# A change to a kernel

A Trainium2 kernel in Tile. Each change is traced through the code before it is run; then its result is given, and at the end why.

## The kernel

This version passes the check below.

~~~python
from collections import deque
from contextlib import ExitStack
import concourse.bass as bass
import concourse.tile as tile
from concourse import bass_isa, mybir
from concourse._compat import with_exitstack
F32 = mybir.dt.float32
I32 = mybir.dt.int32
U8 = mybir.dt.uint8
U16 = mybir.dt.uint16
BF16 = mybir.dt.bfloat16
AF = mybir.ActivationFunctionType
ALU = mybir.AluOpType
AX = mybir.AxisListType
PSUM = bass.MemoryType.PSUM
DRAM = bass.MemoryType.DRAM
P = 128
D = 256
H = 128
LA = 2
CH = 512
ALPHA = 0.01
BETA = 1.0 - ALPHA
LN_EPS = 1e-5
COS_EPS = 1e-4
TINY = 1e-37
MAGIC = 1597463007.0
@with_exitstack
def gnn_stack(ctx: ExitStack, tc: tile.TileContext, a: dict, N: int, out: bass.AP):
    nc = tc.nc
    NT = (N + P - 1) // P
    NP = NT * P
    NB = (NP + CH - 1) // CH
    LASTP = N - (NT - 1) * P
    assert LASTP == P - 1
    def bw(b):
        return min(CH, NP - b * CH)
    def tiles_of(b):
        return range(4 * b, min(4 * b + 4, NT))
    const = ctx.enter_context(tc.tile_pool(name="const", bufs=1))
    big = ctx.enter_context(tc.tile_pool(name="big", bufs=1))
    wts = ctx.enter_context(tc.tile_pool(name="wts", bufs=1))
    cols = ctx.enter_context(tc.tile_pool(name="cols", bufs=2))
    mpool = ctx.enter_context(tc.tile_pool(name="mpool", bufs=2))
    work = ctx.enter_context(tc.tile_pool(name="work", bufs=2))
    dram = ctx.enter_context(tc.tile_pool(name="dram", bufs=1, space=DRAM))
    ps_o = ctx.enter_context(tc.tile_pool(name="ps_o", bufs=5, space=PSUM))
    ps_b = ctx.enter_context(tc.tile_pool(name="ps_b", bufs=3, space=PSUM))
    def bank(name):
        return ps_b.tile([P, CH], F32, tag="pb", name=name)
    engines = mybir.EngineType
    start = tc.manual_schedule(
        engines={engines.PE, engines.Activation, engines.DVE, engines.Pool}
    )
    start.__enter__()
    ones = const.tile([P, P], F32, name="ones")
    nc.vector.memset(ones, 1.0)
    turned = bank("turned")
    for _ in range(8):
        nc.tensor.matmul(turned[:, :P], ones, ones, start=True, stop=True)
    count = const.tile([P, P], F32, name="count")
    nc.vector.memset(count[:, 0:1], 1.0)
    n = 1
    while n < P:
        nc.vector.tensor_scalar(
            count[:, n : 2 * n], count[:, :n], float(n), None, ALU.add
        )
        n *= 2
    part = const.tile([P, P], F32, name="part")
    nc.vector.memset(part, 1.0 / (4 * P))
    for k in range(4):
        nc.tensor.matmul(turned[:, :P], count, part, start=(k == 0), stop=(k == 3))
    ident = const.tile([P, P], F32, name="ident")
    nc.vector.tensor_tensor(ident, turned[:, :P], count, ALU.is_equal)
    V = [
        [big.tile([P, D + 1], F32, name=f"v{i}_{t}") for t in range(NT)]
        for i in range(2)
    ]
    FT = [big.tile([P, 2, CH], F32, name=f"ft{g}") for g in range(NB)]
    mask_d = [dram.tile([P, NT * bw(b)], U8, name=f"mask_d{b}") for b in range(NB)]
    s_d = [dram.tile([1, bw(b)], F32, name=f"s_d{b}") for b in range(NB)]
    a_d = {k: dram.tile([1, 4 * P], F32, name=f"a_d{k}") for k in ("1", "3a", "3b", "3c")}
    t_d = {
        k: [dram.tile([P, 4 * H + 1], F32, name=f"t{k}_d{p}") for p in range(NT // 2)]
        for k in ("0", "2")
    }
    x_d = {
        k: [dram.tile([P, D], F32, name=f"x{k}_d{t}") for t in range(NT)]
        for k in ("2", "3c")
    }
    def load(name, shape, src, pool=wts, tag=None):
        t = pool.tile(shape, F32, tag=tag or name, name=name)
        nc.sync.dma_start(t, src)
        return t
    def load_w(name, pool=wts, tag=None):
        src = a[name].rearrange("(h p) n -> p h n", p=P)
        return load("w_" + name, [P, 2, a[name].shape[1]], src, pool, tag)
    w = {}
    def rsqrt(dst, v, n):
        g = cols.tile([P, n], I32, tag="rs_g", name="rs_g")
        nc.vector.tensor_scalar(g, v.bitcast(I32), -0.5, MAGIC, ALU.mult, ALU.add)
        y = g.bitcast(F32)
        vh = cols.tile([P, n], F32, tag="rs_v", name="rs_v")
        nc.vector.tensor_scalar(vh, v, -0.5, None, ALU.mult)
        for k in range(3):
            q = cols.tile([P, n], F32, tag="rs_q", name="rs_q")
            nc.vector.tensor_tensor(q, y, y, ALU.mult)
            nc.vector.tensor_tensor(q, q, vh, ALU.mult)
            z = dst if k == 2 else cols.tile([P, n], F32, tag="rs_y", name="rs_y")
            nc.vector.scalar_tensor_tensor(z, q, 1.5, y, ALU.add, ALU.mult)
            y = z
    def times(wt, v):
        pr = bank("pr")
        for f in range(2):
            for h in range(2):
                nc.tensor.matmul(
                    pr[:, 2 * f : 2 * f + 2],
                    wt[:, h, f * P : (f + 1) * P],
                    v[:, 2 * h : 2 * h + 2],
                    start=(h == 0),
                    stop=(h == 1),
                )
        return pr[:, :4]
    def gat_rows(key, wt, v):
        c = wts.tile([P, 4], F32, tag="wa", name="wa")
        nc.scalar.copy(
            c.rearrange("p (i f) -> p f i", i=2),
            times(wt, v).rearrange("p (f i) -> p f i", i=2),
        )
        yield
        pr = bank("prt")
        nc.tensor.transpose(pr[:4, :P], c, ident)
        rt = wts.tile([4, P], F32, tag="rt", name="rt")
        nc.scalar.copy(rt, pr[:4, :P])
        nc.sync.dma_start(a_d[key].rearrange("o (c n) -> (o c) n", n=P), rt)
        tag = {"3b": "row_1", "3c": "row_3a"}.get(key, "row_" + key)
        r = wts.tile([P, 2, D], F32, tag=tag, name="row_" + key)
        nc.sync.dma_start(
            r.rearrange("p i n -> p (i n)"),
            a_d[key].rearrange("o n -> (o n)").partition_broadcast(P),
        )
        w["row_" + key] = r
    def load_a(key):
        return load("a_" + key, [P, 4], a["a_" + key])
    def setup1():
        w["1"] = load_w("l1_w")
        wt = load_w("l1_wt", wts, "scratch0")
        v = load_a("1")
        yield
        yield from gat_rows("1", wt, v)
    def setup2():
        wq = load_w("l2_wq", wts, "scratch1")
        wk = load_w("l2_wk", wts, "scratch2")
        bq = load("bq", [P, 2], a["l2_bq"])
        w["v"] = load_w("l2_wvt")
        bv = wts.tile([P, D], F32, tag="bv", name="bv")
        nc.sync.dma_start(bv, a["l2_bv"].partition_broadcast(P))
        w["bv"] = bv
        yield
        pg = bank("pg")
        for f in range(2):
            for h in range(2):
                nc.tensor.matmul(
                    pg[:, f * D : (f + 1) * D],
                    wq[:, h, f * P : (f + 1) * P],
                    wk[:, h, :],
                    start=(h == 0),
                    stop=(h == 1),
                )
        G = wts.tile([P, 2, D], F32, tag="G", name="G")
        nc.scalar.copy(G.rearrange("p s d -> p (s d)"), pg)
        yield
        pu = bank("pu")
        for f in range(2):
            for h in range(2):
                nc.tensor.matmul(
                    pu[:, f : f + 1],
                    wk[:, h, f * P : (f + 1) * P],
                    bq[:, h : h + 1],
                    start=(h == 0),
                    stop=(h == 1),
                )
        u = wts.tile([P, 2], F32, tag="u", name="u")
        nc.scalar.copy(u, pu[:, :2])
        w["G"], w["u"] = G, u
    def setup3a():
        w0t = load_w("l3_w0t", wts, "scratch1")
        w1 = load_w("l3_w1", wts, "scratch2")
        w1t = load_w("l3_w1t", wts, "scratch0")
        v = load_a("3a")
        yield
        pw = bank("pw")
        for f in range(2):
            for h in range(2):
                nc.tensor.matmul(
                    pw[:, f * D : (f + 1) * D],
                    w0t[:, h, f * P : (f + 1) * P],
                    w1[:, h, :],
                    start=(h == 0),
                    stop=(h == 1),
                )
        w01 = wts.tile([P, 2, D], F32, tag="w01", name="w01")
        nc.scalar.copy(w01.rearrange("p s d -> p (s d)"), pw)
        w["3a"] = w01
        yield
        c = wts.tile([P, 4], F32, tag="w1a", name="w1a")
        nc.scalar.copy(c, times(w1t, v))
        yield
        yield from gat_rows("3a", w0t, c)
    def setup3(key, n, tag):
        w[key] = load_w(f"l3_w{n}", wts, tag)
        wt = load_w(f"l3_w{n}t", wts, "scratch1")
        v = load_a(key)
        yield
        yield from gat_rows(key, wt, v)
    def setups():
        for g in (setup1(), setup2(), setup3a()):
            yield from g
            yield
    xTs = {}
    def load_xT(g):
        wd = bw(g)
        xT = work.tile([P, 2, CH], F32, tag="x4k", name="xT", bufs=2)
        src = a["xT"].rearrange("(h p) n -> p h n", p=P)
        if g == 0:
            for q, c in ((nc.scalar, 0), (nc.sync, D)):
                q.dma_start(xT[:, :, c : c + D], src[:, :, c : c + D])
        else:
            nc.sync.dma_start(xT[:, :, :wd], src[:, :, g * CH : g * CH + wd])
        xTs[g] = xT
    def load_x(g):
        for t in tiles_of(g):
            nc.sync.dma_start(V[0][t][:, :D], a["x"][t * P : (t + 1) * P, :])
    def prep0(g):
        wd = bw(g)
        xT = xTs[g]
        ts_ = tiles_of(g)
        ss = cols.tile([P, 2, 4], F32, tag="ss", name="ss")
        if len(ts_) < 4:
            nc.vector.memset(ss, 1.0)
        qks = []
        def squares(k):
            for i in range(2):
                s = qks[k][:, i * H : (i + 1) * H]
                c = ss[:, i, k : k + 1]
                jk = work.tile([P, H], F32, tag=f"sq{i}", name=f"sq{i}", bufs=1)
                if g < 2 and i == 1:
                    nc.vector.tensor_tensor_reduce(
                        jk, s, s, 1.0, 0.0, ALU.mult, ALU.add, c
                    )
                else:
                    nc.scalar.activation(jk, s, AF.Square, accum_out=c)
        for k, t in enumerate(ts_):
            pm = bank("pqk")
            for h in range(2):
                nc.tensor.matmul(
                    pm[:, : 2 * H],
                    xT[:, h, k * P : (k + 1) * P],
                    w["qk"][:, h, :],
                    start=(h == 0),
                    stop=(h == 1),
                )
            tag, bufs = ("y", 6) if g % 2 else ("qk", 4)
            qk = work.tile([P, 2 * H], F32, tag=tag, name="qk", bufs=bufs)
            if g in (1, 2):
                nc.scalar.copy(qk, pm[:, : 2 * H])
            else:
                nc.vector.tensor_copy(qk, pm[:, : 2 * H])
            qks.append(qk)
            if g == 0:
                squares(k)
        yield
        if g > 0:
            for k in range(len(ts_)):
                squares(k)
            yield
        sf = ss.rearrange("p i k -> p (i k)")
        nc.vector.tensor_scalar(sf, sf, COS_EPS * COS_EPS, None, ALU.max)
        rn = cols.tile([P, 8], F32, tag="rn", name="rn")
        rsqrt(rn, sf, 8)
        if g == 1:
            yield
        for k in range(len(ts_)):
            for i in (1, 0):
                s = qks[k][:, i * H : (i + 1) * H]
                c = rn[:, 4 * i + k : 4 * i + k + 1]
                if i == 0:
                    nc.scalar.mul(s, s, c)
                else:
                    nc.vector.tensor_scalar(s, s, c, None, ALU.mult)
        yield
        for i in (1, 0):
            pt = bank("pqkT")
            for k, t in enumerate(ts_):
                s = qks[k][:, i * H : (i + 1) * H]
                nc.tensor.transpose(pt[:, k * P : (k + 1) * P], s, ident)
            if i == 1 and g == 0:
                nc.vector.tensor_copy(FT[g][:, i, :wd], pt[:, :wd])
            else:
                nc.scalar.copy(FT[g][:, i, :wd], pt[:, :wd])
    masks = {}
    def new_mask(b):
        return mpool.tile([P, NT * CH], U8, tag="mask", name="mask")
    def mask(b, j, n=1):
        wd = bw(b)
        return masks[b][:, j * wd : (j + n) * wd]
    def fetch_mask(b):
        m = new_mask(b)
        nc.sync.dma_start(m[:, : NT * bw(b)], mask_d[b])
        return m
    adj_sum = {}
    stages = {}
    adj_order = deque((b, j) for b in range(NB) for j in range(0, NT, 2))
    def load_adj():
        if not adj_order:
            return
        b, j = adj_order.popleft()
        wd = bw(b)
        st = work.tile([P, 2 * CH], I32, tag="stage", name="stage", bufs=3)
        src = a["adj_a"][b] if wd == CH else a["adj_z"]
        nc.sync.dma_start(st[:, : 2 * wd], src[:, j * wd : (j + 2) * wd])
        stages[b, j] = st
    def take_adj(b, j):
        wd = bw(b)
        st = stages.pop((b, j))[:, : 2 * wd]
        if b == 0 and j < 8:
            nc.vector.tensor_scalar(mask(b, j, 2), st, 0, None, ALU.is_gt)
        else:
            t_ = work.tile([P, 2 * CH], BF16, tag="a", name="pos", bufs=3)
            nc.scalar.activation(t_[:, : 2 * wd], st, AF.Relu)
            nc.scalar.activation(mask(b, j, 2), t_[:, : 2 * wd], AF.Sign)
        if j == 0:
            acc = work.tile([P, CH], I32, tag="u", name="acc", bufs=2)
            adj_sum[b] = acc[:, :wd]
            nc.vector.tensor_tensor(adj_sum[b], st[:, :wd], st[:, wd:], ALU.add)
        else:
            acc = adj_sum[b]
            for h in range(2):
                nc.vector.tensor_tensor(
                    acc, acc, st[:, h * wd : (h + 1) * wd], ALU.add
                )
    anyadj = {}
    def sum_adj(b):
        wd = bw(b)
        acc = adj_sum.pop(b)
        af = work.tile([P, CH], F32, tag="e", name="af", bufs=5)
        nc.vector.tensor_copy(af[:, :wd], acc)
        n = len(tiles_of(b))
        pa = bank("pasum")
        for k in range(n):
            nc.tensor.transpose(
                pa[:, k * P : (k + 1) * P], af[:, k * P : (k + 1) * P], ident
            )
        am = cols.tile([P, 4], F32, tag="am0", name="am0")
        nc.vector.tensor_reduce(
            am[:, :n], pa[:, :wd].rearrange("p (k q) -> p k q", q=P), AX.X, ALU.add
        )
        nc.vector.tensor_scalar(am[:, :n], am[:, :n], 0.0, 0.5, ALU.is_gt, ALU.mult)
        anyadj[b] = am
    def masked(b, j, t_):
        wd = bw(b)
        e = work.tile([P, CH], F32, tag="e", name="e", bufs=5)
        nc.vector.scalar_tensor_tensor(
            e[:, :wd], t_[:, :wd], 0.0, mask(b, j), ALU.add, ALU.mult
        )
        return e
    def weights0(b, j):
        wd = bw(b)
        if j % 2 == 0:
            take_adj(b, j)
            load_adj()
        ps = bank("ps")
        nc.tensor.matmul(
            ps[:, :wd],
            FT[j // 4][:, 0, (j % 4) * P : (j % 4 + 1) * P],
            FT[b][:, 1, :wd],
            start=True,
            stop=True,
        )
        t_ = work.tile([P, CH], F32, tag="a", name="ex", bufs=3)
        nc.scalar.activation(t_[:, :wd], ps[:, :wd], AF.Exp)
        return masked(b, j, t_)
    gq = {}
    def block2(b):
        wd = bw(b)
        g = work.tile([P, 2, CH], F32, tag="x4k", name="gT", bufs=2)
        for o in range(2):
            pm = bank("pgq")
            for h in range(2):
                nc.tensor.matmul(
                    pm[:, :wd],
                    w["G"][:, h, o * P : (o + 1) * P],
                    FT[b][:, h, :wd],
                    start=(h == 0),
                    stop=(h == 1),
                )
            nc.scalar.activation(
                g[:, o, :wd], pm[:, :wd], AF.Identity, bias=w["u"][:, o : o + 1]
            )
            yield
        gm = cols.tile([P, 2], F32, tag="gm", name="gm")
        nc.vector.tensor_reduce(
            gm, g[:, :, :wd], AX.X, ALU.max, apply_absolute_value=True
        )
        nc.vector.tensor_tensor(gm, gm, gm, ALU.mult)
        g1 = cols.tile([P, 1], F32, tag="g1", name="g1")
        nc.vector.tensor_tensor(g1, gm[:, 0:1], gm[:, 1:2], ALU.add)
        yield
        pn = bank("pn")
        nc.tensor.matmul(pn[:, :1], ones, g1, start=True, stop=True)
        yield
        n2 = cols.tile([P, 1], F32, tag="n2", name="n2")
        nc.vector.tensor_scalar(n2, pn[:, :1], TINY, None, ALU.max)
        off = cols.tile([P, 1], F32, tag="off", name="off")
        rsqrt(off, n2, 1)
        nc.vector.tensor_tensor(off, off, n2, ALU.mult)
        nc.vector.tensor_scalar(off, off, -1.0, 80.0, ALU.mult, ALU.add)
        nc.vector.tensor_scalar(off, off, 0.0, None, ALU.min)
        gq[b] = g, off
    def weights2(b, j):
        wd = bw(b)
        g, off = gq[b]
        ps = bank("ps")
        for h in range(2):
            nc.tensor.matmul(
                ps[:, :wd],
                FT[j // 4][:, h, (j % 4) * P : (j % 4 + 1) * P],
                g[:, h, :wd],
                start=(h == 0),
                stop=(h == 1),
            )
        t_ = work.tile([P, CH], F32, tag="a", name="ex", bufs=3)
        nc.scalar.activation(
            t_[:, :wd], ps[:, :wd], AF.Exp, bias=off, scale=1.0 / D**0.5
        )
        return masked(b, j, t_)
    class Gat:
        def __init__(self, key):
            self.row = w["row_" + key]
            self.sd = cols.tile([P, 2, NT], F32, tag="sd", name="sd")
            self.th = cols.tile([P, NT], F32, tag="th", name="th")
            self.rh = cols.tile([P, NT], F32, tag="rh", name="rh")
            self.nrh = cols.tile([P, NT], F32, tag="nrh", name="nrh")
            self.u = {}
        def scores(self, t, x):
            for i in range(2):
                jk = work.tile([P, D], F32, tag="ejunk", name="ejunk", bufs=2)
                nc.vector.tensor_tensor_reduce(
                    jk,
                    x,
                    self.row[:, i, :],
                    1.0,
                    0.0,
                    ALU.mult,
                    ALU.add,
                    self.sd[:, i, t : t + 1],
                )
        def shift(self, n):
            mx = cols.tile([P, 2], F32, tag="mx", name="mx")
            nc.vector.tensor_reduce(mx, self.sd[:, :, :n], AX.X, ALU.max)
            am = cols.tile([P, 2], F32, tag="am", name="am")
            nc.gpsimd.partition_all_reduce(am, mx, P, bass_isa.ReduceOp.max)
            self.nd = cols.tile([P, 1], F32, tag="nd", name="nd")
            self.nc = cols.tile([P, 1], F32, tag="ncs", name="ncs")
            self.ub = cols.tile([P, 1], F32, tag="ub", name="ub")
            nc.vector.tensor_scalar(self.nd, am[:, 1:2], -BETA, None, ALU.mult)
            nc.vector.tensor_tensor(self.nc, am[:, 0:1], am[:, 1:2], ALU.add)
            nc.vector.tensor_scalar(
                self.nc, self.nc, -BETA, 60.0, ALU.mult, ALU.add
            )
            nc.vector.tensor_scalar(self.nc, self.nc, 0.0, None, ALU.min)
            nc.vector.tensor_tensor(self.ub, self.nc, self.nd, ALU.subtract)
        def keys(self, lo, hi):
            d = self.sd[:, 1, lo:hi]
            nc.scalar.activation(self.th[:, lo:hi], d, AF.Exp, bias=self.nd)
            nc.scalar.activation(
                self.rh[:, lo:hi], d, AF.Exp, bias=self.nc, scale=ALPHA
            )
            nc.vector.tensor_scalar(
                self.nrh[:, lo:hi], self.rh[:, lo:hi], -1.0, None, ALU.mult
            )
        def rows(self, b):
            n = len(tiles_of(b))
            pr = bank("psr")
            nc.tensor.transpose(pr[:n, :P], self.sd[:, 0, 4 * b : 4 * b + n], ident)
            r = cols.tile([4, P], F32, tag="srow", name="srow")
            nc.scalar.copy(r[:n], pr[:n, :P])
            nc.sync.dma_start(s_d[b].rearrange("o (k p) -> (o k) p", p=P), r[:n])
        def block(self, b):
            wd = bw(b)
            u = work.tile([P, CH], F32, tag="u", name="u", bufs=2)
            nc.sync.dma_start(
                u[:, :wd], s_d[b].rearrange("o n -> (o n)").partition_broadcast(P)
            )
            for _ in range(6):
                yield
            nc.scalar.activation(
                u[:, :wd], u[:, :wd], AF.Exp, bias=self.ub, scale=BETA
            )
            self.u[b] = u
        def weights(self, b, j):
            wd = bw(b)
            t_ = work.tile([P, CH], F32, tag="a", name="re", bufs=3)
            nc.scalar.activation(
                t_[:, :wd],
                self.u[b][:, :wd],
                AF.Relu,
                bias=self.nrh[:, j : j + 1],
                scale=self.th[:, j : j + 1],
            )
            e = work.tile([P, CH], F32, tag="e", name="e", bufs=5)
            nc.vector.scalar_tensor_tensor(
                e[:, :wd],
                t_[:, :wd],
                self.rh[:, j : j + 1],
                mask(b, j),
                ALU.add,
                ALU.mult,
            )
            return e
    def strassen(L, b):
        return L.key == "2" or (L.key == "0" and 0 < b < NB - 1)
    def combine(key, p, v):
        b1, b2 = v[2 * p], v[2 * p + 1]
        b11, b12, b21, b22 = b1[:, H:D], b1[:, :H], b2[:, H:D], b2[:, :H]
        t = work.tile([P, 4 * H + 1], F32, tag="x4k", name="tsum", bufs=2)
        t1, t2, t3, t4 = (t[:, c : c + H] for c in (0, H + 1, 2 * H + 1, 3 * H + 1))
        nc.gpsimd.memset(t[:, H : H + 1], 1.0)
        nc.vector.tensor_tensor(t1, b12, b11, ALU.subtract)
        nc.vector.tensor_tensor(t2, b22, t1, ALU.subtract)
        nc.vector.tensor_tensor(t3, b22, b12, ALU.subtract)
        nc.vector.tensor_tensor(t4, t2, b21, ALU.subtract)
        nc.sync.dma_start(t_d[key][p], t)
    tsums = {}
    def fetch_tsum(key, b, p):
        t = work.tile([P, 4 * H + 1], F32, tag="tsum", name="tsums", bufs=3)
        nc.sync.dma_start(t, t_d[key][p])
        tsums[b, p] = t
    def sums(b, e1, e2):
        hw = bw(b) // 2
        x = work.tile([P, 4, D], F32, tag="acc", name="ssum", bufs=2)
        s1, s2, s3, s4 = (x[:, i, :hw] for i in range(4))
        e11, e21 = e1[:, :hw], e1[:, hw : 2 * hw]
        e12, e22 = e2[:, :hw], e2[:, hw : 2 * hw]
        nc.vector.tensor_tensor(s3, e11, e21, ALU.subtract)
        nc.vector.tensor_tensor(s1, e21, e22, ALU.add)
        nc.vector.tensor_tensor(s2, s1, e11, ALU.subtract)
        nc.vector.tensor_tensor(s4, e12, s2, ALU.subtract)
        return e11, e12, e22, s1, s2, s3, s4
    def places(pos, b):
        o = H + 1
        m = {
            1: ((0, 0, o), (0, o, o)),
            2: ((0, 2 * o, o), (2, 0, o)),
            5: ((2, o, o), (2, 2 * o, o)),
            3: ((3, 0, H), (3, H, H)),
            4: ((3, D, H), (3, D + H, H)),
            6: ((1, 0, H), (1, H, H)),
            7: ((1, D, H), (1, D + H, H)),
        }
        return {
            k: [(g, pos[g][:, c : c + n]) for g, c, n in v[: bw(b) // D]]
            for k, v in m.items()
        }
    def products(pos, b, p, es, v):
        e11, e12, e22, s1, s2, s3, s4 = es
        t = tsums.pop((b, p))
        b1, b2 = v[2 * p], v[2 * p + 1]
        where = places(pos, b)
        todo = []
        x = {1: e11, 2: e12, 3: s4, 4: e22, 5: s1, 6: s2, 7: s3}
        y = {
            1: b1[:, H:],
            2: b2[:, H:],
            3: b2[:, :H],
            4: t[:, 3 * H + 1 :],
            5: t[:, : H + 1],
            6: t[:, H + 1 : 2 * H + 1],
            7: t[:, 2 * H + 1 : 3 * H + 1],
        }
        for k, i in (
            (1, 0), (1, 1), (2, 0), (7, 0), (7, 1), (6, 0), (6, 1),
            (2, 1), (5, 0), (5, 1), (4, 0), (4, 1), (3, 0), (3, 1),
        ):
            if i < len(where[k]):
                g, o = where[k][i]
                todo.append((g, o, x[k][:, i * P : (i + 1) * P], y[k]))
        banks = [t[0] for t in todo]
        for i, (g, o, x, y) in enumerate(todo):
            nc.tensor.matmul(
                o,
                x,
                y,
                start=(p == 0 and g not in banks[:i]),
                stop=(p == NT // 2 - 1 and g not in banks[i + 1 :]),
            )
    def joined(pos, b, c):
        w_ = places(pos, b)
        q = bw(b) // D
        o = H + 1
        def both(k):
            bank_, at, n = {
                1: (0, 0, o), 5: (2, o, o), 3: (3, 0, H), 4: (3, D, H), 6: (1, 0, H), 7: (1, D, H)
            }[k]
            v = pos[bank_][:, at : at + 2 * n].rearrange("p (s n) -> p s n", n=n)
            return v[:, :q, :H]
        c11, c12 = c[:, :q, H:], c[:, :q, :H]
        c21, c22 = c[:, q : 2 * q, H:], c[:, q : 2 * q, :H]
        add, sub = ALU.add, ALU.subtract
        z = cols.tile([P, 4], F32, tag="zc", name="zs")
        nc.scalar.copy(c22, both(1))
        def sums(k):
            v = pos[{1: 0, 5: 2}[k]][:, {1: 0, 5: o}[k] :]
            return v[:, : 2 * o].rearrange("p (s n) -> p s n", n=o)[:, :q, H]
        nc.vector.tensor_copy(z[:, :q], sums(1))
        nc.vector.tensor_copy(z[:, q : 2 * q], sums(5))
        for i in range(q):
            nc.vector.tensor_tensor(
                z[:, i : i + 1], z[:, i : i + 1], w_[2][i][1][:, H:], add
            )
            nc.vector.tensor_tensor(c[:, i, H:], c22[:, i], w_[2][i][1][:, :H], add)
        nc.vector.tensor_tensor(c22, c22, both(6), add)
        nc.vector.tensor_tensor(c21, c22, both(7), add)
        nc.vector.tensor_tensor(c12, c22, both(5), add)
        nc.vector.tensor_tensor(c22, c21, both(5), add)
        nc.vector.tensor_tensor(c21, c21, both(4), sub)
        nc.vector.tensor_tensor(c12, c12, both(3), add)
        return z[:, : 2 * q]
    def turn(x4, n, out, steps=3):
        half = "p k (n t) -> p t k n"
        pl = work.tile([P, 4, 2, D], U16, tag="x4k", name="planes", bufs=2)
        for t in range(2):
            nc.scalar.copy(pl[:, :n, t, :], x4[:, :n, :].bitcast(U16).rearrange(half, t=2)[:, t])
        yield
        tr = work.tile([P, 16, P], U16, tag="stage", name="turned", bufs=3)
        nc.sync.dma_start_transpose(
            out=tr[:, : 4 * n, :], in_=pl[:, :n].rearrange("p k t n -> p (k t n)")
        )
        for _ in range(steps):
            yield
        trv = tr[:, : 4 * n, :].rearrange("p (k t h) i -> p t k h i", t=2, h=2)
        for t in range(2):
            nc.vector.tensor_copy(out(t), trv[:, t])
        yield
    class Sum:
        def __init__(self):
            self.acc = cols.tile([P, D], F32, tag="xsum", name="xsum")
            nc.gpsimd.memset(self.acc, 0.0)
        def add(self, t, x):
            r = LASTP if t == NT - 1 else P
            nc.vector.tensor_tensor(self.acc[:r], self.acc[:r], x[:r], ALU.add)
        def close(self, v):
            pm = bank("pmean")
            nc.tensor.matmul(pm[:, :D], ones, self.acc, start=True, stop=True)
            row = work.tile([P, D], F32, tag="mrow", name="mrow", bufs=1)
            nc.scalar.mul(row, pm[:, :D], 1.0 / N)
            nc.sync.dma_start(v[P - 1 : P, :D], row[P - 1 : P, :])
    def finish(L, b, pos):
        cur, nxt = V[L.i % 2], V[(L.i + 1) % 2]
        ts_ = list(tiles_of(b))
        n = len(ts_)
        wd = bw(b)
        st = cols.tile([P, 4, 2], F32, tag="st", name="st")
        ys = []
        def stats(k):
            bn = cols.tile([P, nc.vector.BN_STATS_DIM], F32, tag="bn", name="bn")
            nc.vector.bn_stats(bn, ys[k])
            nc.vector.bn_aggr(st[:, k, :], bn)
        def follow(ks, vals):
            for k in ks:
                if b == NB - 2:
                    L.late.append((ts_[k], vals[k]))
                else:
                    L.sum.add(ts_[k], vals[k])
                if L.gat_next is not None:
                    L.gat_next.scores(ts_[k], vals[k])
        if L.key == "0":
            am = anyadj.pop(b)[:, :n]
            if strassen(L, b):
                y4 = work.tile([P, 4, D], F32, tag="x4k", name="y4", bufs=2)
                z_ = joined(pos, b, y4)
                nc.vector.tensor_scalar(z_, z_, TINY, None, ALU.max)
            else:
                z_ = cols.tile([P, 4], F32, tag="zc", name="zc")
                for k in range(n):
                    nc.vector.tensor_scalar(
                        z_[:, k : k + 1], pos[k][:, D : D + 1], TINY, None, ALU.max
                    )
            c1 = cols.tile([P, 4], F32, tag="c1", name="c1")
            nc.vector.reciprocal(c1[:, :n], z_[:, :n])
            nc.vector.tensor_tensor(c1[:, :n], c1[:, :n], am, ALU.mult)
            for k in range(n):
                if strassen(L, b):
                    y = y4[:, k, :]
                    nc.scalar.mul(y, y, c1[:, k : k + 1])
                else:
                    y = work.tile([P, D], F32, tag="y", name="y", bufs=6)
                    nc.scalar.mul(y, pos[k][:, :D], c1[:, k : k + 1])
                ys.append(y)
            yield
            z0 = cols.tile([P, 4], F32, tag="z0", name="z0")
            nc.vector.tensor_scalar(z0[:, :n], z_[:, :n], 0.1, None, ALU.is_lt)
            c2 = cols.tile([P, 4], F32, tag="c2", name="c2")
            nc.vector.tensor_scalar(c2[:, :n], am, -1.0, 2.0, ALU.mult, ALU.add)
            for k, t in enumerate(ts_):
                nc.vector.scalar_tensor_tensor(
                    ys[k], cur[t][:, :D], c2[:, k : k + 1], ys[k], ALU.mult, ALU.add
                )
                if k % 2:
                    yield
            pl = bank("plone")
            nc.tensor.transpose(pl[:n, :P], z0[:, :n], ident)
            lone = cols.tile([4, P], U8, tag="lone", name="lone")
            nc.scalar.copy(lone[:n], pl[:n, :P])
            nc.sync.dma_start(mask_d[b], masks[b][:, : NT * wd])
            nc.sync.dma_start(
                mask_d[b][P - 1 : P, (NT - 1) * wd :].rearrange(
                    "o (k p) -> (o k) p", p=P
                ),
                lone[:n],
            )
            for k in range(n):
                stats(k)
                if k % 2:
                    yield
        else:
            p4 = work.tile([P, 4, D], F32, tag="stage", name="p4", bufs=3)
            if L.key == "2":
                z = joined(pos, b, p4)
                nc.vector.tensor_scalar(z, z, TINY, None, ALU.max)
                nc.vector.reciprocal(z, z)
                for k in range(n):
                    nc.scalar.mul(p4[:, k, :], p4[:, k, :], z[:, k : k + 1])
            else:
                for k, t in enumerate(ts_):
                    ri = cols.tile([P, 1], F32, tag="ri", name="ri", bufs=4)
                    nc.vector.tensor_scalar(
                        ri, pos[k][:, D : D + 1], TINY, None, ALU.max
                    )
                    nc.vector.reciprocal(ri, ri)
                    nc.scalar.mul(p4[:, k, :], pos[k][:, :D], ri)
            if L.key in x_d:
                x4 = work.tile([P, 4, D], F32, tag="stage", name="x4", bufs=3)
                xr = [x4[:, k, :] for k in range(4)]
                for k, t in enumerate(ts_):
                    nc.sync.dma_start(xr[k], x_d[L.key][t])
            else:
                xr = [cur[t][:, :D] for t in ts_]
            yield
            es, pTs = {}, {}
            final = L.key == "3c" and b == NB - 1
            if L.key != "2" and not final:
                pT4 = work.tile([P, 4, 2, P], F32, tag="x4k", name="pT4", bufs=2)
                yield from turn(
                    p4,
                    n,
                    lambda t: pT4[:, :n].bitcast(U16).rearrange(
                        "p k h (i t) -> p t k h i", t=2
                    )[:, t],
                    5 if b == NB - 2 else 3,
                )
                pTs = {k: pT4[:, k] for k in range(n)}
            def turned(k):
                pt = bank("ppT")
                for h in range(2):
                    nc.tensor.transpose(
                        pt[:, h * P : (h + 1) * P], p4[:, k, h * P : (h + 1) * P], ident
                    )
                pT = work.tile([P, 2, P], F32, tag="y", name="pT", bufs=6)
                nc.vector.tensor_copy(pT.rearrange("p h n -> p (h n)"), pt[:, :D])
                pTs[k] = pT
            def projected(k):
                if L.key == "2":
                    src = p4[:, k, :]
                else:
                    pm = bank("pproj")
                    pT = pTs.pop(k)
                    for h in range(2):
                        nc.tensor.matmul(
                            pm[:, :D],
                            pT[:, h, :],
                            w[L.w][:, h, :],
                            start=(h == 0),
                            stop=(h == 1),
                        )
                    src = pm[:, :D]
                e = work.tile([P, D], F32, tag="elu_e", name="elu_e", bufs=2)
                if L.key == "2":
                    nc.vector.tensor_scalar(e, src, 0.0, None, ALU.min)
                    nc.scalar.activation(e, e, AF.Exp)
                else:
                    nc.scalar.activation(e, src, AF.Relu, scale=-1.0)
                    nc.scalar.activation(e, e, AF.Exp, scale=-1.0)
                if L.hidden:
                    y = work.tile([P, D], F32, tag="y", name="z", bufs=6)
                    nc.vector.tensor_scalar(y, src, 0.0, None, ALU.max)
                else:
                    y = work.tile([P, D], F32, tag="y", name="y", bufs=6)
                    nc.vector.scalar_tensor_tensor(
                        y, src, 0.0, xr[k], ALU.max, ALU.add
                    )
                es[k] = e
                ys.append(y)
            def activated(k):
                e, y = es.pop(k), ys[k]
                x = nxt[ts_[k]][:, :D] if L.hidden else y
                nc.vector.scalar_tensor_tensor(x, e, -1.0, y, ALU.add, ALU.add)
                if L.hidden:
                    follow([k], {k: x})
                else:
                    stats(k)
            for p in range(n + 2):
                if p >= 2:
                    activated(p - 2)
                    if b == NB - 2:
                        yield
                if 1 <= p <= n:
                    projected(p - 1)
                if p < n and final:
                    turned(p)
                if p > 0 or final:
                    yield
        if not L.hidden:
            v = cols.tile([P, 4], F32, tag="var", name="var")
            nc.vector.tensor_scalar(v[:, :n], st[:, :n, 1], LN_EPS, None, ALU.add)
            r = cols.tile([P, 4], F32, tag="rstd", name="rstd")
            rsqrt(r[:, :n], v[:, :n], n)
            yield
            if L.key in ("1", "3c"):
                o4 = work.tile([P, 4, D], F32, tag="stage", name="o4", bufs=3)
                dsts = [o4[:, k, :] for k in range(n)]
            else:
                dsts = [nxt[t][:, :D] for t in ts_]
            for k, t in enumerate(ts_):
                nc.vector.tensor_scalar(
                    dsts[k],
                    ys[k],
                    st[:, k, 0:1],
                    r[:, k : k + 1],
                    ALU.subtract,
                    ALU.mult,
                )
                if L.key == "3c":
                    q = LASTP if t == NT - 1 else P
                    nc.sync.dma_start(out[t * P : t * P + q, :], dsts[k][:q])
                elif L.key in ("1", "2"):
                    nc.sync.dma_start(x_d["2" if L.key == "1" else "3c"][t], dsts[k])
                if k == 1:
                    yield
            if L.key == "3c":
                return
            yield
            if L.key == "1":
                yield from turn(
                    o4,
                    n,
                    lambda t: FT[b].bitcast(U16).rearrange(
                        "p h (k i t) -> p t k h i", k=4, t=2
                    )[:, t, :n],
                )
                for k, t in enumerate(ts_):
                    pm = bank("pv")
                    for h in range(2):
                        nc.tensor.matmul(
                            pm[:, :D],
                            FT[b][:, h, k * P : (k + 1) * P],
                            w["v"][:, h, :],
                            start=(h == 0),
                            stop=(h == 1),
                        )
                    nc.vector.tensor_tensor(nxt[t][:, :D], pm[:, :D], w["bv"], ALU.add)
                    if k % 2:
                        yield
                        if b < NB - 1:
                            combine("2", t // 2, nxt)
                dsts = [nxt[t][:, :D] for t in ts_]
            for k in range(0, n, 2):
                follow((k, k + 1), dsts)
                yield
        if L.gat_next is not None:
            if b == NB - 2:
                yield
                L.gat_next.shift(ts_[-1] + 1)
                yield
                L.gat_next.keys(0, ts_[-1] + 1)
                yield
            else:
                for _ in range(3):
                    yield
            L.gat_next.rows(b)
        if b == NB - 1:
            for t, x in L.late:
                yield
                L.sum.add(t, x)
            yield
            L.sum.close(nxt[NT - 1])
            if L.key == "1":
                yield
                combine("2", NT // 2 - 1, nxt)
            if L.gat_next is not None:
                L.gat_next.keys(ts_[0], NT)
    class Layer:
        def __init__(self, i, key, gat=False, hidden=False):
            self.i, self.key, self.is_gat, self.hidden = i, key, gat, hidden
            self.w = key
            self.gat = self.gat_next = self.sum = None
            self.late = []
    layers = [
        Layer(0, "0"),
        Layer(1, "1", gat=True),
        Layer(2, "2"),
        Layer(3, "3a", gat=True, hidden=True),
        Layer(4, "3b", gat=True, hidden=True),
        Layer(5, "3c", gat=True),
    ]
    pending = deque()
    def advance():
        while pending:
            try:
                next(pending[0])
                return
            except StopIteration:
                pending.popleft()
    def ahead(L, b):
        if L.is_gat:
            yield from L.gat.block(b)
        elif L.key == "2":
            yield from block2(b)
    steps = [(L, b, j) for L in layers for b in range(NB) for j in range(NT)]
    made = deque()
    def make(s):
        if s >= len(steps):
            return
        L, b, j = steps[s]
        if strassen(L, b) and j % 2 == 0:
            fetch_tsum(L.key, b, j // 2)
        if L.is_gat:
            made.append(L.gat.weights(b, j))
        else:
            made.append((weights0 if L.key == "0" else weights2)(b, j))
            if strassen(L, b) and j % 2:
                e2, e1 = made.pop(), made.pop()
                made.append(None)
                made.append(sums(b, e1, e2))
    for i in range(2):
        for t in range(NT):
            nc.gpsimd.memset(V[i][t][:, D : D + 1], 1.0)
    w["qk"] = load_w("l0_wqk")
    load_xT(0)
    load_xT(1)
    load_adj()
    load_x(0)
    load_adj()
    masks[0] = new_mask(0)
    prep = [prep0(0), prep0(1)]
    next(prep[0])
    next(prep[1])
    next(prep[0])
    next(prep[0], None)
    for s in range(LA):
        make(s)
    prep.pop(0)
    setup = setups()
    pre = iter(())
    for s, (L, b, j) in enumerate(steps):
        last = L.key == "3c"
        first = L.key == "0" and b == 0
        if j == 0:
            wo, no = (CH, 4) if strassen(L, b) else (D + 1, len(tiles_of(b)))
            pos = [ps_o.tile([P, wo], F32, tag="po", name="po") for _ in range(no)]
        if first:
            g, part = (j + 4) // 4, j % 4
            if part == 2 and g + 1 < NB:
                load_x(g + 1)
                if g + 2 < NB:
                    load_xT(g + 2)
                prep.append(prep0(g + 1))
                next(prep[-1])
                if g > 1:
                    next(prep[-1])
                else:
                    next(prep[0])
                    next(prep.pop(0), None)
            if j == 3:
                next(prep[0])
            if g < NB and g > 1 and part < 2:
                next(prep[0], None)
                if part == 1:
                    prep.pop(0)
        if j == 0 and first:
            load_x(1)
            load_xT(2)
            make(s + LA)
            next(prep[0])
        elif j == 1 and first:
            make(s + LA)
            next(prep[0])
        else:
            make(s + LA)
        es = made.popleft()
        if not strassen(L, b):
            for k in range(len(pos)):
                nc.tensor.matmul(
                    pos[k],
                    es[:, k * P : (k + 1) * P],
                    V[L.i % 2][j],
                    start=(j == 0),
                    stop=(j == NT - 1),
                )
        elif j % 2:
            products(pos, b, j // 2, es, V[L.i % 2])
        if s == 3:
            start.__exit__(None, None, None)
        if L.key == "0" and j == NT - 1 - LA:
            sum_adj(b)
        if first and 0 <= j - 9 < NT // 2:
            combine("0", j - 9, V[0])
        advance()
        if L.key == "0" and b < NB - 1:
            if j == 8:
                masks[b + 1] = new_mask(b + 1)
        elif j == 8 and not (last and b == NB - 1):
            nb = (b + 1) % NB
            masks[nb] = fetch_mask(nb)
        if (b, j) == (1, 0):
            if L.key == "1":
                setup = setup3("3b", 2, "w_l0_wqk")
            elif L.key == "3a":
                setup = setup3("3c", 3, "w_l1_w")
        if b >= 1 and j % 3 == 1:
            next(setup, None)
        nl, nb = (L, b + 1)
        if nb == NB:
            nl, nb = (None if last else layers[L.i + 1]), 0
        begin = 14
        if j == 20:
            while pending:
                advance()
        if nl is not None and nl.key != "0":
            if j == begin:
                pre = ahead(nl, nb)
            if j >= begin:
                next(pre, None)
        if j == NT - 1:
            if b == 0 and not last:
                nl = layers[L.i + 1]
                L.sum = Sum()
                if nl.is_gat:
                    if nl.key == "1":
                        while "row_1" not in w:
                            next(setup)
                    nl.gat = Gat(nl.key)
                    L.gat_next = nl.gat
            pending.append(finish(L, b, pos))
            advance()
    while pending:
        advance()
def kernel(**inputs):
    import numpy as np
    import concourse.bacc as bacc
    from concourse.bass_utils import run_bass_kernel_spmd
    g = {k: np.asarray(v) for k, v in inputs.items()}
    N = g["x"].shape[0]
    NT = (N + P - 1) // P
    NP = NT * P
    x = np.zeros((NP, D), np.float32)
    x[:N] = g["x"]
    adj = np.zeros((NP, NP), np.int32)
    adj[:N, :N] = g["adj"].T
    nf = NP // CH
    def blocks(cols, n, wd):
        return cols.reshape(NT, P, n, wd).transpose(2, 1, 0, 3).reshape(n, P, NT * wd)
    def acol(v):
        return np.asarray(v).reshape(2, 2, P).transpose(2, 1, 0).reshape(P, 4)
    arrays = {
        "x": x,
        "xT": x.T,
        "adj_a": blocks(adj[:, : nf * CH], nf, CH),
        "adj_z": blocks(adj[:, nf * CH :], 1, NP - nf * CH)[0],
        "l0_wqk": np.concatenate([g["L0_gnn_Wq"].T, g["L0_gnn_Wk"].T], axis=1),
        "l1_w": g["L1_gnn_W"],
        "l1_wt": g["L1_gnn_W"].T,
        "a_1": acol(g["L1_gnn_a"]),
        "l2_wq": g["L2_gnn_Wq"],
        "l2_wk": g["L2_gnn_Wk"],
        "l2_wvt": g["L2_gnn_Wv"].T,
        "l2_bq": g["L2_gnn_bq"].reshape(2, P).T,
        "l2_bv": g["L2_gnn_bv"],
        "l3_w0t": g["L3_gnn_W0"].T,
        "l3_w1": g["L3_gnn_W1"],
        "l3_w1t": g["L3_gnn_W1"].T,
        "a_3a": acol(g["L3_gnn_a1"]),
        "l3_w2": g["L3_gnn_W2"],
        "l3_w2t": g["L3_gnn_W2"].T,
        "a_3b": acol(g["L3_gnn_a2"]),
        "l3_w3": g["L3_gnn_W3"],
        "l3_w3t": g["L3_gnn_W3"].T,
        "a_3c": acol(g["L3_gnn_a3"]),
    }
    arrays = {"in_" + k: np.ascontiguousarray(v) for k, v in arrays.items()}
    nc = bacc.Bacc("TRN2", target_bir_lowering=False, num_devices=1)
    aps = {
        k[3:]: nc.dram_tensor(
            k, v.shape, mybir.dt.from_np(v.dtype), kind="ExternalInput"
        ).ap()
        for k, v in arrays.items()
    }
    o = nc.dram_tensor("out_x", g["x"].shape, F32, kind="ExternalOutput").ap()
    with tile.TileContext(nc) as tc:
        gnn_stack(tc, aps, N, o)
    r = run_bass_kernel_spmd(nc, [arrays], core_ids=[0])
    return r.results[0]["out_x"]
~~~

## The check

Each version is built for the chip and then run in the instruction-level simulator with its race detector on. The run must end, and the outputs must be finite and agree with the reference within bounds. A version can fail by a data race, a semaphore race, a deadlock, NaN or inf, wrong values, a read of memory that it has not written, or a refusal by the build. The simulator fills memory that was never written with NaN and refuses most reads of bytes that still belong to an earlier tile. Tile gives a tile its slot at its first write; tiles of one tag take their slots in the order in which the code first writes them, while other ready work may be reordered; a deadlock over slots is found when the kernel is built. The race detector takes semaphore waits and drains, with what follows from them, as order. Queue order serves between TensorE's matmuls and transposes, except in the row-tile case below; on another engine it does not order a compute instruction's write after an earlier compute instruction's read, whatever the distance. It also counts as data races, when nothing orders them, two engines on one PSUM bank and 32-partition quadrant, reads included; two matmuls from different row tiles of one tiling mode into one bank and quadrant; and two Pool instructions in which different Q7 cores both read or both write the same 16 partitions, the cores being counted from each operand's start partition. A wait on an engine's compute instruction covers its earlier compute instructions. Most reads of SBUF or PSUM bytes last written under another tensor's name are refused, padding included.

## Change 1, to the kernel above

~~~diff
--- before.py
+++ after.py
@@ -481,11 +481,10 @@
             )
         def rows(self, b):
             n = len(tiles_of(b))
-            pr = bank("psr")
-            nc.tensor.transpose(pr[:n, :P], self.sd[:, 0, 4 * b : 4 * b + n], ident)
-            r = cols.tile([4, P], F32, tag="srow", name="srow")
-            nc.scalar.copy(r[:n], pr[:n, :P])
-            nc.sync.dma_start(s_d[b].rearrange("o (k p) -> (o k) p", p=P), r[:n])
+            nc.sync.dma_start(
+                s_d[b].rearrange("o (k p) -> (o p) k", p=P),
+                self.sd[:, 0, 4 * b : 4 * b + n],
+            )
         def block(self, b):
             wd = bw(b)
             u = work.tile([P, CH], F32, tag="u", name="u", bufs=2)
@@ -626,7 +625,7 @@
         nc.vector.tensor_tensor(c21, c21, both(4), sub)
         nc.vector.tensor_tensor(c12, c12, both(3), add)
         return z[:, : 2 * q]
-    def turn(x4, n, out, steps=3):
+    def turn(x4, n, out, steps=4):
         half = "p k (n t) -> p t k n"
         pl = work.tile([P, 4, 2, D], U16, tag="x4k", name="planes", bufs=2)
         for t in range(2):
@@ -698,8 +697,8 @@
                     nc.scalar.mul(y, pos[k][:, :D], c1[:, k : k + 1])
                 ys.append(y)
             yield
-            z0 = cols.tile([P, 4], F32, tag="z0", name="z0")
-            nc.vector.tensor_scalar(z0[:, :n], z_[:, :n], 0.1, None, ALU.is_lt)
+            lone = cols.tile([P, 4], U8, tag="lone", name="lone")
+            nc.vector.tensor_scalar(lone[:, :n], z_[:, :n], 0.1, None, ALU.is_lt)
             c2 = cols.tile([P, 4], F32, tag="c2", name="c2")
             nc.vector.tensor_scalar(c2[:, :n], am, -1.0, 2.0, ALU.mult, ALU.add)
             for k, t in enumerate(ts_):
@@ -708,16 +707,12 @@
                 )
                 if k % 2:
                     yield
-            pl = bank("plone")
-            nc.tensor.transpose(pl[:n, :P], z0[:, :n], ident)
-            lone = cols.tile([4, P], U8, tag="lone", name="lone")
-            nc.scalar.copy(lone[:n], pl[:n, :P])
             nc.sync.dma_start(mask_d[b], masks[b][:, : NT * wd])
             nc.sync.dma_start(
                 mask_d[b][P - 1 : P, (NT - 1) * wd :].rearrange(
-                    "o (k p) -> (o k) p", p=P
+                    "o (k p) -> (o p) k", p=P
                 ),
-                lone[:n],
+                lone[:, :n],
             )
             for k in range(n):
                 stats(k)
@@ -757,7 +752,7 @@
                     lambda t: pT4[:, :n].bitcast(U16).rearrange(
                         "p k h (i t) -> p t k h i", t=2
                     )[:, t],
-                    5 if b == NB - 2 else 3,
+                    7 if b == NB - 2 else 4,
                 )
                 pTs = {k: pT4[:, k] for k in range(n)}
             def turned(k):
@@ -857,6 +852,7 @@
                     lambda t: FT[b].bitcast(U16).rearrange(
                         "p h (k i t) -> p t k h i", k=4, t=2
                     )[:, t, :n],
+                    6 if b == NB - 2 else 4,
                 )
                 for k, t in enumerate(ts_):
                     pm = bank("pv")
@@ -928,12 +924,19 @@
             yield from block2(b)
     steps = [(L, b, j) for L in layers for b in range(NB) for j in range(NT)]
     made = deque()
+    begun = set()
     def make(s):
         if s >= len(steps):
             return
         L, b, j = steps[s]
-        if strassen(L, b) and j % 2 == 0:
-            fetch_tsum(L.key, b, j // 2)
+        if j % 2 == 0:
+            if strassen(L, b) and j == 0 and (L.key, b) not in begun:
+                fetch_tsum(L.key, b, 0)
+            if s + 2 < len(steps):
+                L2, b2, j2 = steps[s + 2]
+                if strassen(L2, b2):
+                    fetch_tsum(L2.key, b2, j2 // 2)
+                    begun.add((L2.key, b2))
         if L.is_gat:
             made.append(L.gat.weights(b, j))
         else:
~~~

### Trace

1. The diff, hunk by hunk.
 - `rows`: the transpose through `bank("psr")`, the scalar copy and tag "srow" go. One DMA now sends `self.sd[:, 0, 4*b : 4*b+n]` to `s_d[b]`, viewed as `(o p) k`.
 - `turn`: the default `steps` goes from 3 to 4, so one more yield.
 - `finish`, layer "0": `z0`, its transpose and bank "plone" go. `lone` becomes U8 `[P, 4]`, written by VectorE.
 - Mask DMA: the destination is viewed as `(o p) k` and the source is `lone[:, :n]`.
 - The `pT4` turn: 7 or 4 steps instead of 5 or 3.
 - The `o4` turn: 6 when `b == NB - 2`, else 4, where it was 3.
 - `make`: tag "tsum" (bufs 3) is fetched one pair earlier, when step s is made for step s+2, with a set `begun` for the first one.

2. Sizes. N is not printed. `LASTP == P - 1`, a non-empty `adj_z` and `q = bw(b) // D` for the last block of layer "2" require NT = 4m+2. The order of the passing code also needs the flush at `j == 20` to precede `make` of the last pair at j = NT-4. NT = 22 would put that at j = 18, before the flush, while NT = 26 puts it at 22. With NT = 26: N = 3327, NB = 7, and the last block b = 6 has wd = 256 and n = 2. The counts below use these.

3. `rows`: is the layout the same? The old path put sd[p, 0, 4b+k] at row k, column p, thus at offset k·128+p. The new view sends partition p, column k to k·128+p, the same offset. `(o p)` merges a dimension of size 1, as the old `(o k)` on `mask_d` did with a row pitch unlike k's. The last dimension is strided, which the Trainium skill (DMA page) describes as one descriptor per element: 512 short ones over k = 16 engines, about 32 each and far below 65,535. Slow, but legal.

4. `rows`: who writes sd? `scores` writes `sd[:, i, t]` for each t of the block through `follow`, which is traced before `rows(b)`. For b = 5, `shift` and `keys` come in between as before. Tile tracks the VectorE to DMA edge. The removed bank takes its own waits with it, and nothing else read it.

5. `lone`: VectorE writes U8 to SBUF, as `take_adj` does with its mask. `is_lt` gives 0 or 1, and columns :n are both written and read. lone[p, k] goes to (NT-1)·wd + k·128 + p of row 127, as before. The whole-mask DMA and this one overlap in `mask_d[b]`, and Tile sees the write after write on that one tensor. `fetch_mask` comes a layer later. Nothing wrong here.

6. The longer turns: do extra yields delay something past its reader? The pending generators are drained by `if j == 20: while pending: advance()`. `Gat.block` for the next layer starts at j = 14 and reads `s_d[0]`, written long before. Its Exp needs `self.ub` at the seventh `next(pre)`, j = 20, which stands after the drain. `Gat.weights(0, 24)` is made at j = 22, after the drain. FT[6] is read by `weights2(0, 24)`, also made at j = 22. These hold.

7. Slots of "tsum". At an even step j, `make(s + LA)` makes j+2 and fetches pair (j+4)/2. Pairs j/2, j/2+1 and j/2+2 are then live, and pair j/2-1 was used by `products` at step j-1. Three live tiles, bufs=3: fits, with no cycle.

8. Does the earlier fetch still follow the writer in trace order? For layer "0", `combine("0", j - 9, V[0])` runs at j = 9 to 21 of block 0. The first fetch for block 1 comes at step j = 22 (making 24, s+2 being block 1, j 0). Pair 12 was combined at j = 21. Good. `begun` prevents a second fetch of pair 0 at the block starts.

9. Layer "2", block 0. Pairs 0 to 11 come from `if b < NB - 1: combine("2", t // 2, nxt)` in layer "1" finishes for b = 0 to 5. The finish for b = 5 is drained by j = 20 of block 6. Pair 0 is fetched at j = 22 of block 6, so it is fine.

10. Pair 12 (tiles 24 and 25). Its only writer is `combine("2", NT // 2 - 1, nxt)` at the end of finish(layer "1", b = 6), since the inner combine excludes b = NB-1. Its fetch: layer "2", block 0, step j = 20 calls `make(s + LA)` for j = 22, where `steps[s + 2]` is j2 = 24, so `fetch_tsum("2", 0, 12)`. Before the change that fetch was in making 24, at step 22.

11. Where is the generator by then? Its first advance is at j = 25 of layer "1", the second at j = 0, and advance number j+2 at step j. `make` precedes `advance()` in a step, so 21 advances have run before step 20's make. Yields for b = 6, n = 2: 1 after p4; first turn 2 to 7; loop p = 1, 2, 3 gives 8 to 10; rstd 11; k == 1 gives 12; 13; second turn 14 to 19; pv 20; follow 21; four `L.late` entries 22 to 25; 26 before `close`; 27 before `combine`.

12. So `combine` needs the 28th advance (26th with the old turn lengths), and runs only in the drain at j = 20, after the make of that same step. The fetch `nc.sync.dma_start(t, t_d[key][p])` is therefore traced before any write of `t_d["2"][12]`. Tile builds its edges from trace order, so the later DMA write becomes a write after this read, and no wait can bring the data forward.

13. Could something else have filled that DRAM tile? `t_d` has a separate tile per key and p, and `combine` is its only writer. Other blocks of layer "2" fetch pair 12 after the drain. The first fetch reads never-written DRAM; its NaN would feed `products` at j = 25 through y[4] to y[7]. How the builder treats a tile read before its first write is not printed.

14. Weighing. The strided DMAs and the U8 `lone` hold, and the longer turns stay under the drain. The certain fault is the prefetch of pair 12 of layer "2", block 0, one pair ahead of a drain it used to follow. It should show first as a read of unwritten memory; NaN downstream, or a refusal at build, are lesser possibilities.

Verdict before the run: it reads memory that it has not written, or goes out of bounds (chance of passing: 4 in 100).

### Result

The version produced NaN or inf.

~~~text
NonfiniteError: t2_d12_213 has 65664 nan elements, 100%
~~~

## Trying a fix

Steps 10 to 12 found this fault: `t2_d12_213` is `t_d["2"][12]`, and 65664 is 128 · 513, its whole `[P, 4 * H + 1]` shape. The drain must precede step 20's `make`; moving it to step 19 keeps every prefetch.

~~~diff
--- before.py
+++ after.py
@@ -1037,5 +1037,5 @@
             nl, nb = (None if last else layers[L.i + 1]), 0
         begin = 14
-        if j == 20:
+        if j == 19:
             while pending:
                 advance()
~~~

At step 19 the drain runs `combine("2", 12, nxt)` before step 20 traces the fetch of pair 12, so the fetch becomes a read after that write. `self.ub` and FT[6] come no later than before. The risk is slots: the "x4k" tile of `combine` still follows both `gT` tiles and waits for block 0's last `weights2` matmuls, which do not need pair 12. "tsum" still holds three live tiles. A fault hidden in later layers remains possible. Chance of passing: 86 in 100.

The patched version passed the check.

The run confirms that `combine` of the last pair, drained at step 19, cures the fault; the patched version was not run on a chip. "The drain must precede step 20's `make`" is too strong: that one fetch could instead stay at step 22. The patch keeps every prefetch but gives up one step of spreading in each block where a generator is still pending at step 19. The change's other hunks were not tested alone.

## Why change 1 failed

A read traced before its tile's only write cannot be ordered after it: among accesses to one tile's data, Tile makes an access wait only for those traced before it, and the simulator fills the unwritten tile with NaN. Before the change, the fetch came while making j = 24, at step 22, after the drain. A chip would be harmed too (not run): stale HBM bytes would enter `products`.

The trace in hindsight. The verdict named the right fault, but not the reported class: the run counts as NaN or inf, not as a read of unwritten memory. Steps 10 to 12 decided it: the sole writer, the early fetch, and 21 advances against 28 needed; the recount agrees. Step 14 ranked the symptoms wrongly: it called NaN a lesser possibility.

Step 2 rested on an unprinted N and took NT = 26. The failing pair bears it out, since the last pair is `NT // 2 - 1` and NT is even. Step 13's doubt about the builder is settled: it did not refuse the read before the write. Step 5's "a layer later" is false for mask 0: `fetch_mask(0)` is called at j = 8 of block 6 of layer "0" itself, though still long after `finish` wrote `mask_d[0]`.

To carry over. When a read of a tile, such as a prefetch, moves earlier, find the write that it needs and see whether that write is still traced before it. Where the write sits in a generator, count the advances, above all for the last pair at a layer boundary.
